# A change to a kernel

A Trainium2 kernel in raw Bass. Each change is traced through the code before it is run; then its result is given, and at the end why.

## The inputs

From the reference program:

~~~python
kernel_name = 'mk_recurrent_d1_jaxref_r8_8d5eb6'
~~~

The reference program's inputs, by name, type and shape:

~~~text
L0_attn_hidden_states: float32 [2, 1024, 512]
L0_attn_W_in: float32 [2048, 512]
L0_attn_conv_w: float32 [1024, 4]
L0_attn_conv_b: float32 [1024]
L0_attn_W_x: float32 [64, 1024]
L0_attn_W_dt: float32 [1024, 32]
L0_attn_b_dt: float32 [1024]
L0_attn_A_log: float32 [1024, 16]
L0_attn_D: float32 [1024]
L0_attn_W_out: float32 [512, 1024]
L0_ffn_gate_w: float32 [512, 8]
L0_ffn_expert_w: float32 [8, 512, 512]
~~~

## The kernel

This version passes the check below. Parts that the changes do not touch are left out, as marked.

~~~python
from contextlib import ExitStack
import concourse.bass as bass
from concourse import mybir
F32 = mybir.dt.float32
I32 = mybir.dt.int32
ALU = mybir.AluOpType
ACT = mybir.ActivationFunctionType
AX_X = mybir.AxisListType.X
P = 128
BATCH, SEQ, H = 2, 1024, 512
D_IN, N, K, R, E = 1024, 16, 4, 32, 8
TOK = BATCH * SEQ
TC = 512
NCH = TOK // TC
PER_ROW = SEQ // TC
NT = D_IN // P
HK = H // P
TT = TC // P
NG = 4
NQ = N // NG
CH = P // NG
NR = P // CH
UNITS = NR * NQ
# ... lines 24 to 26 left out
LNEXP, SILU = "natural_log_exp_and_others", "silu_and_others"
TILES = NCH * NT
QUADS = NQ * TILES
RING = 4
REP = 16 * NR
RT = SEQ // P
SLOTS = 2 * RT + E - 1
ROWS = SLOTS * P
# ... lines 35 to 40 stand in the diff
    return SLOT_STEPS.get(NT * (c % PER_ROW) + t, (None, None))
def early_x(c, t):
    return EARLY_X.get(t) if c < NCH - 1 else None
# ... lines 44 to 47 left out
def on_pool(m):
    return m % NQ in POOL_QUADS.get(m // NQ % (PER_ROW * NT), ())
def dve_pairs(m):
    return m - pool_pairs(m)
def kept_states(m):
    c, rest = divmod(m, NQ * NT)
    kept = 2 * NQ * NT * ((c + 1) // 2)
    return kept + (2 * rest if c % PER_ROW < PER_ROW - 1 else 0)
def scan_moe(nc, x, wx_in, wg_in, wdt_in, wxp, wring, gate_w, means, a_log, conv_w, conv_b, d_skip,
             token_ids, route_consts, bc_dram, rep_rows, xn_rows, xnT_rows, order, slot_rows, s_rows, out):
    with ExitStack() as ctx:
# ... lines 59 to 62 left out
        def sem(name):
            return ctx.enter_context(nc.semaphore(name))
        xnT = sb("xnT", 2, HK, TC)
        w_out = sb("w_out", NT, H)
        drive = sb("drive", RING, NR, TC)
        rep = sb("rep", 2, NR, 2, TC)
        w_ring = sb("w_ring", 2, HK, H)
        w_x = sb("w_x", HK, P)
        w_g = sb("w_g", HK, P)
        w_dt = sb("w_dt", NT, P)
        w_ssm = sb("w_ssm", NT, SSM)
        w_gate = sb("w_gate", HK, CH)
        mean_w = sb("mean_w", SSM)
        eps = sb("eps", 1)
        xy = sb("xy", 2, NT, TC)
        gate = sb("gate", TC)
        moe = sb("moe", TT, H)
        b_all, c_all = sb("b_all", NQ, TC), sb("c_all", NQ, TC)
        x_pad = sb("x_pad", TC + K - 1)
        halo = sb("halo", NT, K - 1)
        no_halo = sb("no_halo", K - 1)
        t_e, t_w, t_l = sb("t_e", TC), sb("t_w", TC), sb("t_l", TC)
        dtu = sb("dtu", 2, TC)
        dt, u = dtu[:, 0, :], dtu[:, 1, :]
        dt_in = sb("dt_in", TC)
        x_slot = sb("x_slot", H)
        xT_slot = sb("xT_slot", HK, P)
# ... lines 90 to 93 left out
        cw, cb, dsk = sb("cw", NT * K), sb("cb", NT), sb("dsk", NT)
# ... lines 95 to 100 left out
        e_row = sb("e_row", BATCH * SLOTS, dtype=I32)
        slot_tok = sb("slot_tok", BATCH * SLOTS, dtype=I32)
        spare = [moe[:, i, :] for i in range(TT)]
        ident_i, stats, mv = spare[0][:, 0:P], spare[1][:, 0:96], spare[1][:, 96:128]
        stats, mv = stats.rearrange("p (k f) -> p k f", f=6), mv.rearrange("p (k f) -> p k f", f=2)
        nv, nl, nr, nt_, m1 = (spare[1][:, 128 + 16 * k:144 + 16 * k] for k in range(5))
        logit, rank, cmp_ = (spare[2][:, 128 * k:128 * (k + 1)].rearrange("p (t e) -> p t e", e=E) for k in range(3))
        first, both, pos = (spare[0][:, 128 * k:128 * (k + 1)].rearrange("p (t e) -> p t e", e=E) for k in (1, 2, 3))
        ahead, sel = (spare[1][:, 128 * k:128 * (k + 1)].rearrange("p (t e) -> p t e", e=E) for k in (2, 3))
        count, tiles, tile0, tile1 = (spare[2][:, 384 + 16 * k:400 + 16 * k].rearrange("p (b e) -> p b e", e=E)
                                      for k in range(4))
        consts = spare[3][:, 0:2 * P + SLOTS]
        before, ones, slot_no = consts[:, 0:P], consts[:, P:2 * P], consts[:, 2 * P:2 * P + SLOTS]
        r1, r2, e1, e2, e_no = (spare[3][:, lo:lo + n] for lo, n in ((288, 16), (304, 16), (320, 16), (336, 16), (352, BATCH * SLOTS)))
        logit_T, past = res, res[:, 0:BATCH * SLOTS * E].rearrange("p (b j e) -> p b j e", j=SLOTS, e=E)
        x_in = rep[:, :, :, :, :].rearrange("p a r k t -> p (a r k) t")
        x_w = drive[:, 0:2, :, :].rearrange("p s r t -> p (s r) t")
        later_xnT = xy[:, 1, :, :].rearrange("p (c k) t -> p c k t", k=HK)
        second = [x_slot[:, :], xT_slot[:, :, :].rearrange("p k m -> p (k m)"), y_slot[:, :], res[:, :]]
# ... lines 120 to 126 stand in the diff
            return (x_ps[:, :], dt_ps[:, :], f_ps[:, :], sc[:, 0, :])[i]
        def gate_bank(c, t):
            return x_ps if t == NT - 1 and c < NCH - 1 else dt_ps
        def residual(c, i):
# ... lines 131 to 136 stand in the diff
        s_wx, s_wg = sem("s_wx"), sem("s_wg")
        s_wdt = sem("s_wdt")
        s_dtu = sem("s_dtu")
        s_wr = [sem(f"s_wr{s}") for s in range(2)]
        s_bc0 = sem("s_bc0")
        s_b = [sem(f"s_b{q}") for q in range(NQ)]
        s_c = [sem(f"s_c{q}") for q in range(NQ)]
        s_rep = [sem(f"s_rep{a}") for a in range(2)]
        s_wo = sem("s_wo")
# ... lines 146 to 154 left out
        xn_ok = sem("xn_ok")
        tr_mm, tr_ev = sem("tr_mm"), sem("tr_ev")
        lgT_mm, lgT_ok, lg_mm = sem("lgT_mm"), sem("lgT_ok"), sem("lg_mm")
        lg_d, lg_e = sem("lg_d"), sem("lg_e")
        pick_ok, pos_mm = sem("pick_ok"), sem("pos_mm")
        slot_ok, prob_ok = sem("slot_ok"), sem("prob_ok")
        tok_zero = sem("tok_zero")
        s_zero, s_xn = sem("s_zero"), sem("s_xn")
        s_scat, s_list = [sem(f"s_scat{b}") for b in range(BATCH)], sem("s_list")
# ... lines 164 to 169 left out
        x_mm, x_ev = sem("x_mm"), sem("x_ev")
        pad_ok, tap_ok, halo_ok = sem("pad_ok"), sem("tap_ok"), sem("halo_ok")
        conv_ok, x_ok = sem("conv_ok"), sem("x_ok")
# ... lines 173 to 178 left out
        decay_ok, drive_ok, scan_ok = sem("decay_ok"), sem("drive_ok"), sem("scan_ok")
# ... lines 180 to 186 left out
        x_t = x.rearrange("(n p) h -> n p h", p=P)
        out_t = out.rearrange("(n p) h -> n p h", p=P)
        w_rows = wring.rearrange("e p k m -> (e p) k m")
        block = ctx.enter_context(nc.Block())
        def column(t, q, r):
            return t * UNITS + q * NR + r
        def low_done(eng, m):
            if on_pool(m):
# ... lines 195 to 205 stand in the diff
            for dst, src in ((a_neg[:, :], a_log), (w_ssm[:, :, :], wxp), (w_gate[:, :, :], gate_w),
                             (cw[:, :], conv_w), (cb[:, :], conv_b), (dsk[:, :], d_skip),
                             (mean_w[0:SSM, :], means), (tok_ids[:, :], token_ids),
                             (consts[:, :], route_consts)):
                sp.dma_start(dst, src).then_inc(s_const, 16)
            for g in range(1, NCH):
                for i in range(TT):
                    sp.dma_start(x_in[:, g * TT + i, :], x_t[g * TT + i]).then_inc(s_x[g], 16)
# ... lines 214 to 217 left out
            def load_w_x(j):
                if j > NT:
                    sp.wait_ge(x_mm, j)
# ... lines 221 to 225 left out
            for b in range(BATCH):
                sp.dma_start(order[b].rearrange("(p j) o -> p (j o)", p=P),
                             slot_tok[:, SLOTS * b:SLOTS * (b + 1)]).then_inc(s_zero, 16)
            for k in range(16):
                sp.wait_ge(xn_ok, k + 1)
                sp.dma_start(xn_rows[P * k:P * (k + 1), :], x_in[:, k, :]).then_inc(s_xn, 16)
            for c in range(2, NCH):
                sp.wait_ge(tr_ev, TT * (c + 1))
                sp.dma_start(xnT_rows[c - 2], later_xnT[:, c - 2, :, :]).then_inc(s_stage, 16)
            def load_order(b):
                sp.wait_ge(s_scat[b], 16 * 2 * RT)
# ... lines 237 to 239 left out
            def load_expert(b, j):
# ... lines 241 to 244 left out
                row = sp.value_load(e_row[0:1, SLOTS * b + j:SLOTS * b + j + 1], min_val=0, max_val=P * (E - 1))
# ... lines 246 to 249 left out
                sp.dma_start(xnT[:, c % 2, :, :], xnT_rows[c - 2]).then_inc(s_xnT, 16)
            def spread(k):
# ... lines 252 to 258 stand in the diff
                                 rows.broadcast_to([CH, NG, 2 * TC])).then_inc(s_rep[k % 2], 16)
            def store_rows(c):
                sp.wait_ge(dtin_ok, c + 1)
                sp.dma_start(bc_dram[c], dt_in[R:R + 2 * N, :]).then_inc(s_bc0, 16)
            def spread_rows(c, q, k, dst, done):
                rows = bc_dram[c, k:k + N, :].rearrange("(o g q) t -> q o g t", o=1, q=NQ)[q]
                sp.dma_start(dst[:, q, :], rows.broadcast_to([CH, NG, TC])).then_inc(done[q], 16)
            def spread_b(c, q):
# ... lines 267 to 273 stand in the diff
                    m = NQ * (NT * c - 1) + q
                    low_done(sp, m)
# ... lines 276 to 284 left out
                sp.wait_ge(s_keep, 16 * TT * (b + 1))
                sp.dma_start(w_ring[:, 0, :, :], s_rows[b].rearrange("(i p) h -> p i h", p=P)).then_inc(s_s, 16)
# ... lines 287 to 293 stand in the diff
                    sp.wait_ge(o_add, TT * c)
                sp.dma_start(w_ring[:, 1, :, :], rows).then_inc(s_res[c], 16)
            store_rows(0)
            for q in range(NQ):
                spread_b(0, q)
            sp.wait_ge(s_xn, 16 * 16)
            sp.wait_ge(tr_mm, 16)
# ... lines 301 to 312 stand in the diff
                    load_residual(c - 1)
                if chunk_end:
                    store_rows(c + 1)
                    for q in range(NQ):
# ... lines 317 to 360 left out
        def _(pool):
# ... lines 362 to 366 left out
            def put_in_order(b, lo, hi):
                for k in range(RT * b + lo, RT * b + hi):
# ... lines 369 to 374 stand in the diff
                m = SLOTS * b + j
                if b and j == 0:
# ... lines 377 to 383 left out
            def gather_pairs(c, lo, hi):
                b = c // PER_ROW
                if lo == 0:
# ... lines 387 to 389 left out
                for i in range(lo, hi):
# ... lines 391 to 396 left out
            def drives(m):
                n, q = divmod(m, NQ)
                if n >= TILES:
                    return
                c, t = divmod(n, NT)
                if m >= RING:
                    pool.wait_ge(sum_ok, m - RING + 1)
                if q == 0:
                    rep_landed(pool, n)
                if t == 0:
                    pool.wait_ge(s_b[q], 16 * (c + 1))
                pool.tensor_tensor(drive[:, m % RING, :, :], rep[:, n % 2, :, 1, :],
                                   b_all[:, q:q + 1, :].broadcast_to([P, NR, TC]), ALU.mult).then_inc(drive_ok, 1)
            def low_products(m):
                n, q = divmod(m, NQ)
# ... lines 412 to 414 left out
                pool.wait_ge(scan_ok, NR * m + 2)
# ... lines 416 to 419 left out
                pool.tensor_tensor(drive[:, m % RING, 0:2, :], drive[:, m % RING, 0:2, :],
                                   c_all[:, q:q + 1, :].broadcast_to([P, 2, TC]), ALU.mult).then_inc(pool_ok, 1)
            def add_residual(c, i):
                k = TT * c + i
# ... lines 424 to 434 stand in the diff
                b, even = c // PER_ROW, c % PER_ROW == 0
                first_slot, second_slot = slots_at(c, t)
                after_odd, after_even = c and even and t == 0, not even and t == NT - 2
                added = c - 1 if (c and even and t == 1) or (not even and t == NT - 1) else None
                drives(NQ * n + 2)
                low_products(NQ * n)
# ... lines 441 to 466 stand in the diff
                    if not even:
                        add_residual(added, 3)
# ... lines 469 to 471 left out
            for i in range(TT):
                add_residual(NCH - 1, i)
# ... lines 474 to 479 stand in the diff
                ins.then_inc(act_link, 1)
                act.wait_ge(act_link, links[0])
            def copy_transposed(tiles):
                for k in tiles:
                    act.wait_ge(tr_mm, k + 1)
                    c, j = divmod(k, TT)
                    to = xnT[:, c, :, :] if c < 2 else later_xnT[:, c - 2, :, :]
                    act.copy(to[:, :, P * j:P * (j + 1)],
# ... lines 488 to 505 stand in the diff
                act.activation(xy[:, c % 2, t, :], xy[:, c % 2, t, :], ACT.Silu).then_inc(x_ok, 1)
            act.wait_ge(ln_v, 1)
            link(act.activation(nl[:, 0:TT], nv[:, 0:TT], ACT.Ln))
            act.activation(nr[:, 0:TT], nl[:, 0:TT], ACT.Exp, scale=-0.5).then_inc(ln_r, 1)
            act.wait_ge(s_const, 16 * 9)
# ... lines 511 to 532 stand in the diff
                    act.wait_ge(dt_ok, k)
                act.activation(t_e[:, :], dt_ps[:, :], ACT.Abs).then_inc(abs_ok, 1)
                act.wait_ge(abs_ok, k + 1)
                act.activation(t_e[:, :], t_e[:, :], ACT.Exp, scale=-1.0).then_inc(exp_ok, 1)
                act.wait_ge(exp_ok, k + 1)
                act.activation(t_w[:, :], t_e[:, :], ACT.Identity, bias=1.0)
                act.activation(t_l[:, :], t_e[:, :], ACT.Ln, bias=1.0).then_inc(ln_ok, 1)
            def keep_dt(k):
# ... lines 541 to 543 left out
                act.copy(dt, dt_ps[:, :]).then_inc(dt_cp, 1)
            def keep_states(m, h):
                n, q = divmod(m, NQ)
# ... lines 547 to 549 left out
                lo = column(t, q, 2 * h)
                if h == 0 and on_pool(m):
                    last = drive[:, m % RING, 0:2, TC - 1]
                else:
                    last = sc[:, 2 * h:2 * h + 2, TC - 1]
                act.activation(state[:, lo:lo + 2], last, ACT.Copy).then_inc(state_ok, 1)
            def decays(m, h):
                n, q = divmod(m, NQ)
# ... lines 558 to 560 left out
                if m:
                    if h:
                        act.wait_ge(high_ok, m)
                    elif on_pool(m - 1):
                        act.wait_ge(scan_ok, NR * (m - 1) + 2)
# ... lines 566 to 572 left out
                for r in (2 * h, 2 * h + 1):
                    lo = column(t, q, r)
                    act.activation(sc[:, r, :], rep[:, n % 2, r, 0, :], ACT.Exp,
                                   scale=a_neg[:, lo:lo + 1]).then_inc(decay_ok, 1)
            def copy_slot_T(b, j):
# ... lines 578 to 585 left out
                act.copy(xT_slot[:, :, :], f_ps[:, :].rearrange("p (k t) -> p k t", k=HK)).then_inc(xt_ev, 1)
            def copy_slot_y(b, j):
# ... lines 588 to 595 left out
                act.copy(y_slot[:, :], f_ps[:, :]).then_inc(f_ev, 1)
# ... lines 597 to 602 left out
            def copy_out(c, i):
# ... lines 604 to 606 left out
                act.copy(moe[:, i, :], x_ps[:, :]).then_inc(s_ev, 1)
# ... lines 608 to 611 left out
            def keep_rows(k):
                act.wait_ge(dt_cp, k + 1)
                act.wait_ge(dt_ok, k + 1)
                if k >= 2:
                    rep_landed(act, k - 2)
                act.dma_start(rep_rows[k % 2], dtu[:, :, :].rearrange("p k t -> p (k t)")).then_inc(s_dtu, 16)
            def diagonal(n):
                if n:
                    act.wait_ge(skip_mm, n)
                act.activation(diag[:, :], ident[:, :], ACT.Copy, scale=dsk[:, n % NT:n % NT + 1]).then_inc(diag_ok, 1)
# ... lines 622 to 627 left out
            def scale_first(c):
                if c == 0:
                    act.wait_ge(prob_ok, 1)
                for i in range(TT):
                    act.wait_ge(s_pair[i], 16 * 2 * (c + 1))
                    act.activation(moe[:, i, :], moe[:, i, :], ACT.Copy,
                                   scale=p1[:, TT * c + i:TT * c + i + 1]).then_inc(scaled, 1)
            def silu_moe(c, lo, hi):
                act.wait_ge(comb_ok, TT * c + hi)
                act.activation(moe[:, lo:hi, :], moe[:, lo:hi, :], ACT.Silu).then_inc(moe_ok, hi - lo)
# ... lines 638 to 642 left out
            def rms_root(c):
                act.wait_ge(mean_mm, c + 1)
# ... lines 645 to 655 stand in the diff
                c, t = divmod(n, NT)
                m = NQ * n
# ... lines 658 to 672 left out
                if t < NT - 1:
                    keep_rows(n + 1)
# ... lines 675 to 678 left out
                if early is not None:
                    copy_x(NT * (c + 1) + early)
# ... lines 681 to 684 left out
                if chunk_end:
                    keep_rows(n + 1)
                decays(m + 2, 0)
                act.preload_act_table_set(SILU)
                if left is not None:
                    silu_x(NT * (c + 1) + left)
# ... lines 691 to 718 left out
            act.preload_act_table_set(SILU)
# ... lines 720 to 722 left out
        def _(dve):
# ... lines 724 to 728 left out
            def newton(v, r, t):
                link(dve.tensor_tensor(t, v, r, ALU.mult))
                link(dve.tensor_tensor(t, t, r, ALU.mult))
                link(dve.tensor_scalar(t, t, -0.5, 1.5, ALU.mult, ALU.add))
                link(dve.tensor_tensor(r, r, t, ALU.mult))
# ... lines 734 to 737 left out
            def variances(chunks):
                for g in chunks:
                    dve.wait_ge(s_x[g], 16 * TT)
                    for k in range(g * TT, (g + 1) * TT):
                        dve.bn_stats(stats[:, k, :], x_in[:, k, :]).then_inc(dve_link, 1)
                        links[0] += 1
                dve.wait_ge(dve_link, links[0])
                lo, hi = chunks[0] * TT, (chunks[-1] + 1) * TT
                for k in range(lo, hi):
                    dve.bn_aggr(mv[:, k, :], stats[:, k, :]).then_inc(dve_link, 1)
# ... lines 748 to 768 stand in the diff
                    dve.wait_ge(lg_mm, 1)
                    link(dve.tensor_copy(logit[:, :, :].rearrange(per_chunk, j=TT),
                                         sc[:, 3, :].rearrange("p (j c f) -> p c j f", c=NCH, f=CH)[:, :, :, 0:E]))
                    link(dve.tensor_reduce(m1, logit[:, :, :], AX_X, ALU.max))
                    link(dve.memset(rank[:, :, :], 0.0))
                for e in range(lo, hi):
                    if e:
                        dve.tensor_tensor(cmp_[:, :, 0:e], logit[:, :, e:e + 1].broadcast_to([P, 16, e]),
                                          logit[:, :, 0:e], ALU.is_gt).then_inc(dve_link, 1)
                        links[0] += 1
                    dve.tensor_tensor(cmp_[:, :, e:E], logit[:, :, e:e + 1].broadcast_to([P, 16, E - e]),
                                      logit[:, :, e:E], ALU.is_ge).then_inc(dve_link, 1)
                    links[0] += 1
                    dve.wait_ge(dve_link, links[0])
                    link(dve.tensor_tensor(rank[:, :, :], rank[:, :, :], cmp_[:, :, :], ALU.add))
                if hi < E:
                    return
                link(dve.tensor_tensor(logit[:, :, :], logit[:, :, :],
                                       m1.rearrange("p (t o) -> p t o", o=1).broadcast_to([P, 16, E]),
                                       ALU.subtract))
                dve.sem_inc(lg_d, 1)
                link(dve.tensor_scalar(first[:, :, :], rank[:, :, :], 1.0, None, ALU.is_le))
                link(dve.tensor_scalar(both[:, :, :], rank[:, :, :], 2.0, None, ALU.is_le))
                dve.sem_inc(pick_ok, 1)
            def route_rows():
                dve.wait_ge(pos_mm, 1)
                earlier = y_ps[:, 0:128].rearrange("p (t e) -> p t e", e=E)
                in_tile = y_ps[:, 128:256].rearrange("p (b j e) -> p b j e", j=RT, e=E)
                ah = ahead[:, :, :].rearrange(per_row, j=RT)
                link(dve.memset(ahead[:, :, :], 0.0))
                for j in range(1, RT):
                    link(dve.tensor_tensor(ah[:, :, j, :], ah[:, :, j - 1, :], in_tile[:, :, j - 1, :], ALU.add))
                link(dve.tensor_tensor(count[:, :, :], ah[:, :, RT - 1, :], in_tile[:, :, RT - 1, :], ALU.add))
                link(dve.tensor_scalar(tiles[:, :, :], count[:, :, :], 0.0, None, ALU.is_gt))
                for j in range(1, RT):
                    link(dve.scalar_tensor_tensor(out=tiles[:, :, :], in0=count[:, :, :], scalar=float(P * j),
                                                  in1=tiles[:, :, :], op0=ALU.is_gt, op1=ALU.add))
                link(dve.memset(tile0[:, :, :], 0.0))
                for e in range(1, E):
                    link(dve.tensor_tensor(tile0[:, :, e], tile0[:, :, e - 1], tiles[:, :, e - 1], ALU.add))
                link(dve.tensor_tensor(tile1[:, :, :], tile0[:, :, :], tiles[:, :, :], ALU.add))
                link(dve.tensor_tensor(pos[:, :, :], ahead[:, :, :], earlier, ALU.add))
                for b in range(BATCH):
                    link(dve.scalar_tensor_tensor(out=pos[:, RT * b:RT * (b + 1), :],
                                                  in0=tile0[:, b:b + 1, :].broadcast_to([P, RT, E]), scalar=float(P),
                                                  in1=pos[:, RT * b:RT * (b + 1), :], op0=ALU.mult, op1=ALU.add))
                link(dve.tensor_tensor(both[:, :, :], both[:, :, :], first[:, :, :], ALU.subtract))
                for pick, r, row in ((first, r1, row1), (both, r2, row2)):
                    link(dve.tensor_tensor(sel[:, :, :], pick[:, :, :], pos[:, :, :], ALU.mult))
                    link(dve.tensor_reduce(r, sel[:, :, :], AX_X, ALU.add))
                    link(dve.tensor_copy(row[:, :], r))
                for b in range(BATCH):
                    link(dve.tensor_tensor(past[:, b, :, :], tile1[:, b:b + 1, :].broadcast_to([P, SLOTS, E]),
                                           slot_no.rearrange("p (j o) -> p j o", o=1).broadcast_to([P, SLOTS, E]),
                                           ALU.is_le))
                link(dve.tensor_reduce(e_no, past.rearrange("p b j e -> p (b j) e"), AX_X, ALU.add))
                link(dve.tensor_scalar(e_no, e_no, float(E - 1), float(P), ALU.min, ALU.mult))
                link(dve.tensor_copy(e_row[:, :], e_no))
                dve.sem_inc(slot_ok, 1)
            def route_weights():
                dve.wait_ge(lg_e, 1)
                for pick, e_sum in ((first, e1), (both, e2)):
                    link(dve.tensor_tensor(sel[:, :, :], pick[:, :, :], logit[:, :, :], ALU.mult))
# ... lines 832 to 834 left out
                link(dve.tensor_tensor(p1[:, :], e1, r1, ALU.mult))
                dve.tensor_tensor(p2[:, :], e2, r1, ALU.mult).then_inc(prob_ok, 1)
            def convolve(j):
                c, t = divmod(j, NT)
                dve.wait_ge(tap_ok, j + 1)
                if c == 1:
                    dve.wait_ge(s_stage, 16 * (NCH - 2))
                    dve.wait_ge(lgT_mm, 1)
# ... lines 843 to 849 stand in the diff
                        link(tap)
# ... lines 851 to 864 stand in the diff
                link(dve.scalar_tensor_tensor(out=dt_ps[:, :], in0=dt_ps[:, :], scalar=0.0, in1=t_e[:, :],
                                              op0=ALU.max, op1=ALU.add))
                link(dve.scalar_tensor_tensor(out=dt_ps[:, :], in0=t_w[:, :], scalar=-1.0, in1=dt_ps[:, :],
                                              op0=ALU.add, op1=ALU.subtract))
                dve.tensor_tensor(dt_ps[:, :], t_l[:, :], dt_ps[:, :], ALU.subtract).then_inc(sp_ok, 1)
# ... lines 870 to 873 left out
                dve.tensor_tensor(u, dt_ps[:, :], xy[:, c % 2, t, :], ALU.mult).then_inc(dt_ok, 1)
            def scans(m, h):
# ... lines 876 to 882 stand in the diff
                for r in (2 * h, 2 * h + 1):
                    lo = column(t, q, r)
                    to = drive[:, m % RING, r, :] if h == 0 and on_pool(m) else sc[:, r, :]
                    dve.wait_ge(decay_ok, NR * m + r + 1)
                    dve.tensor_tensor_scan(to, sc[:, r, :], drive[:, m % RING, r, :],
                                           state[:, lo:lo + 1] if follows else 0.0,
                                           ALU.mult, ALU.add).then_inc(scan_ok, 1)
            def products(m, h):
                n, q = divmod(m, NQ)
                c, t = divmod(n, NT)
                dve.wait_ge(scan_ok, NR * m + 2 * h + 2)
                if t == 0:
                    dve.wait_ge(s_c[q], 16 * (c + 1))
                dve.tensor_tensor(drive[:, m % RING, 2 * h:2 * h + 2, :], sc[:, 2 * h:2 * h + 2, :],
                                  c_all[:, q:q + 1, :].broadcast_to([P, 2, TC]),
                                  ALU.mult).then_inc(high_ok if h else low_ok, 1)
# ... lines 899 to 905 left out
            def gate_tile(n):
                c, t = divmod(n, NT)
                dve.wait_ge(sum_ok, NQ * (n + 1))
                dve.wait_ge(g_ok, n + 1)
                dve.tensor_tensor(xy[:, c % 2, t, :], y_ps[:, :], gate[:, :], ALU.mult).then_inc(gated, 1)
            def combine(c):
                for i in range(TT):
                    k = TT * c + i
                    dve.wait_ge(scaled, k + 1)
                    dve.scalar_tensor_tensor(out=moe[:, i, :], in0=second[i], scalar=p2[:, k:k + 1], in1=moe[:, i, :],
                                             op0=ALU.mult, op1=ALU.add).then_inc(comb_ok, 1)
            def out_tile(c, i):
# ... lines 918 to 923 left out
                dve.tensor_tensor(moe[:, i, :], s_part, moe[:, i, :], ALU.mult).then_inc(o_mul, 1)
            def rms(c):
                dve.wait_ge(ssm_r, c + 1)
                r, mean, tmp = t_w[0:SSM, :], x_ps[0:SSM, :], t_l[0:SSM, :]
                link(dve.scalar_tensor_tensor(out=mean, in0=mean, scalar=RMS_EPS, in1=r, op0=ALU.add, op1=ALU.mult))
                link(dve.tensor_tensor(mean, mean, r, ALU.mult))
                link(dve.scalar_tensor_tensor(out=tmp, in0=mean, scalar=-3.0, in1=r, op0=ALU.add, op1=ALU.mult))
                if c:
                    dve.wait_ge(s_bc0, 16 * c)
# ... lines 933 to 941 stand in the diff
                early, late = early_x(c, t), late_x(c, t)
                chunk_end = t == NT - 1 and c < NCH - 1
# ... lines 944 to 955 left out
                if early is not None:
                    convolve(NT * (c + 1) + early)
# ... lines 958 to 964 left out
                if late is not None:
                    convolve(NT * (c + 1) + late)
# ... lines 967 to 989 left out
        def _(pe):
            pe.wait_ge(id_ok, 1)
            def transposes(tiles):
                for k in tiles:
                    pe.wait_ge(xn_ok, k + 1)
                    if k >= 2:
                        pe.wait_ge(tr_ev, k - 1)
                    for h in range(HK):
                        last = pe.transpose(sc[:, k % 2, P * h:P * (h + 1)], x_in[:, k, P * h:P * (h + 1)],
                                            ident[:, :])
                    last.then_inc(tr_mm, 1)
            def router_logits():
                for h in range(HK):
                    for c in range(NCH):
                        last = pe.matmul(f_ps[CH * c:CH * (c + 1), :], w_gate[:, h, :],
                                         xn_part(c, h), start=(h == 0), stop=(h == HK - 1))
                last.then_inc(lgT_mm, 1)
            def turn_logits():
                pe.wait_ge(lgT_ok, 1)
                for j in range(TT):
                    last = pe.transpose(sc[:, 3, P * j:P * (j + 1)], logit_T[:, P * j:P * (j + 1)], ident[:, :])
                last.then_inc(lg_mm, 1)
            def count_pairs():
                pe.wait_ge(pick_ok, 1)
                for k, m in enumerate((before, ones)):
                    last = pe.matmul(y_ps[:, P * k:P * (k + 1)], m, both[:, :, :].rearrange("p t e -> p (t e)"),
                                     start=True, stop=True)
                last.then_inc(pos_mm, 1)
            def project_x(j, w):
                c, t = divmod(j, NT)
                for h in range(HK):
                    last = pe.matmul(x_bank(j), w(h), xnT[:, c % 2, h, :],
                                     start=(h == 0), stop=(h == HK - 1))
                last.then_inc(x_mm, 1)
            def next_x(j):
                c, t = divmod(j, NT)
                pe.wait_ge(s_wx, 16 * (j - NT + 1))
                pe.wait_ge(conv_ok, j)
# ... lines 1028 to 1036 left out
            def add_ssm(c, t):
                pe.wait_ge(x_ok, NT * c + t + 1)
                mm = pe.matmul(dt_ps[0:SSM, :], w_ssm[:, t, :], xy[:, c % 2, t, :], start=(t == 0), stop=(t == NT - 1))
                if t == NT - 1:
                    mm.then_inc(ssm_mm, 1)
            def means_of(c):
                pe.wait_ge(sq_ok, c + 1)
                pe.wait_ge(x_ok, NT * (c + 1))
                pe.matmul(x_ps[0:SSM, :], mean_w[0:SSM, :], t_e[0:SSM, :], start=True, stop=True).then_inc(mean_mm, 1)
# ... lines 1046 to 1093 left out
            def skip(n):
# ... lines 1095 to 1098 left out
                pe.matmul(y_ps[:, :], diag[:, :], xy[:, c % 2, t, :], start=True, stop=False).then_inc(skip_mm, 1)
            def sums(m):
                low_done(pe, m)
                pe.wait_ge(high_ok, m + 1)
                for r in range(NR):
                    last = pe.matmul(y_ps[CH * r:CH * (r + 1), :], stack[:, :], drive[:, m % RING, r, :],
                                     start=False, stop=(m % NQ == NQ - 1))
                last.then_inc(sum_ok, 1)
            def out_tile(c, i, lo=0, hi=NT):
                k, b = TT * c + i, c // PER_ROW
                if k == 0:
                    pe.wait_ge(s_wo, 16 * 2)
                pe.wait_ge(gated, NT * c + hi)
# ... lines 1112 to 1123 left out
                elif lo == 0:
# ... lines 1125 to 1130 left out
                    else:
                        low_done(pe, QUADS - 1)
                bank = x_ps[:, :] if c % PER_ROW == 0 else out_bank(c, i)
                for t in range(lo, hi):
                    last = pe.matmul(bank, xy[:, c % 2, t, P * i:P * (i + 1)], w_out[:, t, :],
                                     start=(t == 0), stop=(t == NT - 1))
                if hi == NT:
                    last.then_inc(o_mm, 1)
            transposes(range(TT))
            pe.wait_ge(s_const, 16 * 9)
# ... lines 1141 to 1165 stand in the diff
                m = NQ * n
                b, even = c // PER_ROW, c % PER_ROW == 0
# ... lines 1168 to 1188 left out
                if rms_tile:
                    pe.wait_ge(g_ok, n + 1)
                    for s in range(NT):
                        add_ssm(c + 1, s)
# ... lines 1193 to 1218 left out
def kernel(**inputs):
# ... lines 1220 to 1231 left out
    for lo, count in ((0, R), (R, N), (R + N, N)):
# ... lines 1233 to 1239 left out
    w_out = v["W_out"].T.reshape(2, HK, P, H).transpose(0, 2, 1, 3)
# ... lines 1241 to 1271 left out
~~~

## The check

Each version is built for the chip and then run in the instruction-level simulator with its race detector on. The run must end, and the outputs must be finite and agree with the reference within bounds. A version can fail by a data race, a semaphore race, a deadlock, NaN or inf, wrong values, a read of memory that it has not written, or a refusal by the build. The simulator fills memory that was never written with NaN and refuses most reads of bytes that still belong to an earlier tile. The race detector takes semaphore waits and drains, with what follows from them, as order. Queue order serves between TensorE's matmuls and transposes, except in the row-tile case below; on another engine it does not order a compute instruction's write after an earlier compute instruction's read, whatever the distance. It also counts as data races, when nothing orders them, two engines on one PSUM bank and 32-partition quadrant, reads included; two matmuls from different row tiles of one tiling mode into one bank and quadrant; and two Pool instructions in which different Q7 cores both read or both write the same 16 partitions, the cores being counted from each operand's start partition. A wait on an engine's compute instruction covers its earlier compute instructions. Most reads of SBUF or PSUM bytes last written under another tensor's name are refused, padding included.

## Change 1, to the kernel above

~~~diff
--- before.py
+++ after.py
@@ -35,6 +35,7 @@
 POOL_QUADS = {k: (0, 1, 2) if 1 < k < 14 else () for k in range(16)}
 SLOT_STEPS = {2: (None, 0), 3: (1, 2), 4: (3, 4), 5: (5, 6), 6: (7, 8), 7: (9, 10),
               8: (11, 12), 9: (13, 14), 10: (15, 16), 11: (17, 18), 12: (19, 20), 13: (21, 22)}
+TURNS = {2: range(4, 6), 3: range(6, 8), 4: range(8, 10), 5: range(10, 12), 6: range(12, 14), 7: range(14, 16)}
 EARLY_X = {3: 1, 4: 3, 5: 5, 6: 7}
 LATE_X = {2: 0, 3: 2, 4: 4, 5: 6}
 def slots_at(c, t):
@@ -120,7 +121,11 @@
         sc = ps("sc_ps", NR, TC)
         y_ps, x_ps, dt_ps, f_ps = ps("y_ps", TC), ps("x_ps", TC), ps("dt_ps", TC), ps("f_ps", TC)
         def x_bank(j):
-            return sc[:, 2, :] if j < NT and j % 2 else x_ps[:, :]
+            return (x_ps[:, :], sc[:, 2, :], sc[:, 3, :])[j % 3] if j < NT else x_ps[:, :]
+        def padded(j):
+            if j >= NT or j % 3 == 0:
+                return x_pad[:, :]
+            return drive[:, 1 + j % 3, 0:2, :].rearrange("p r t -> p (r t)")[:, 0:TC + K - 1]
         def out_bank(c, i):
             if c < NCH - 1:
                 return x_ps[:, :] if i % 2 == 0 else f_ps[:, :]
@@ -131,6 +136,7 @@
             return w_ring[:, 1, i, :] if c < NCH - 1 else b_all[:, i, :]
         def xn_part(c, h):
             return xnT[:, c, h, :] if c < 2 else later_xnT[:, c - 2, h, :]
+        first_ok = sem("first_ok")
         s_const = sem("s_const")
         s_x = [sem(f"s_x{g}") for g in range(NCH)]
         s_xw = sem("s_xw")
@@ -195,11 +201,15 @@
                 eng.wait_ge(pool_ok, pool_pairs(m + 1))
             else:
                 eng.wait_ge(low_ok, dve_pairs(m + 1))
+        def drives_done(eng, count):
+            eng.wait_ge(first_ok, 1)
+            if count > 1:
+                eng.wait_ge(drive_ok, count - 1)
         def rep_landed(eng, k):
             eng.wait_ge(s_rep[k % 2], REP * (k // 2 + 1))
         @block.sync
         def _(sp):
-            for i in range(TT):
+            for i in range(TT // 2):
                 sp.dma_start(x_in[:, i, :], x_t[i]).then_inc(s_x[0], 16)
             sp.dma_start(x_w[:, :, :].rearrange("p t (k m) -> p t k m", k=HK),
                          wx_in.rearrange("t p k m -> p t k m")).then_inc(s_xw, 16)
@@ -252,7 +262,7 @@
                 sp.wait_ge(s_dtu, 16 * (k + 1))
                 if k >= 2:
                     sp.wait_ge(decay_ok, UNITS * (k - 1))
-                    sp.wait_ge(drive_ok, NQ * (k - 1))
+                    drives_done(sp, NQ * (k - 1))
                 for r in range(NR):
                     rows = rep_rows[k % 2, CH * r:CH * (r + 1), :].rearrange("c (o f) -> c o f", o=1)
                     sp.dma_start(rep[:, k % 2, r, :, :].rearrange("p k t -> p (k t)"),
@@ -267,7 +277,7 @@
                 if q == 0:
                     sp.wait_ge(s_bc0, 16 * (c + 1))
                 if c:
-                    sp.wait_ge(drive_ok, NQ * (NT * c - 1) + q + 1)
+                    drives_done(sp, NQ * (NT * c - 1) + q + 1)
                 spread_rows(c, q, 0, b_all, s_b)
             def spread_c(c, q):
                 if c:
@@ -287,7 +297,7 @@
             def load_residual(c):
                 rows = x[TC * c:TC * (c + 1), :].rearrange("(i p) h -> p i h", p=P)
                 if c == NCH - 1:
-                    sp.wait_ge(drive_ok, QUADS)
+                    drives_done(sp, QUADS)
                     sp.dma_start(b_all[:, :, :], rows).then_inc(s_res[c], 16)
                     return
                 if c % PER_ROW:
@@ -301,12 +311,13 @@
             spread(0)
             for q in range(NQ):
                 spread_c(0, q)
-            for half in range(2):
-                sp.dma_start(w_out[:, HK * half:HK * (half + 1), :], wring[E + half]).then_inc(s_wo, 16)
             for n in range(TILES):
                 c, t = divmod(n, NT)
                 b, even = c // PER_ROW, c % PER_ROW == 0
                 first_slot, second_slot = slots_at(c, t)
+                if n == 3:
+                    for half in range(2):
+                        sp.dma_start(w_out[:, HK * half:HK * (half + 1), :], wring[E + half]).then_inc(s_wo, 16)
                 chunk_end = t == NT - 1 and c < NCH - 1
                 if not even and t == NT - 2:
                     load_kept(c - 1)
@@ -369,6 +380,12 @@
                     for row in (row1, row2):
                         pool.indirect_dma_start(order[b][:, :], bass.IndirectOffsetOnAxis(ap=row[:, k:k + 1], axis=0),
                                                 tok_ids[:, k:k + 1], None).then_inc(s_scat[b], 16)
+            def puts_at(n, q):
+                if n < 2:
+                    return 0, NQ * n + q, NQ * n + q + 1
+                if n < 6 and q in (0, 2):
+                    return 1, 2 * (n - 2) + q // 2, 2 * (n - 2) + q // 2 + 1
+                return 0, 0, 0
             def gather_slot(b, j):
                 if j is None:
                     return
@@ -424,11 +441,7 @@
                 pool.wait_ge(o_mul, k + 1)
                 pool.wait_ge(s_res[c], 16)
                 pool.tensor_tensor(moe[:, i, :], moe[:, i, :], residual(c, i), ALU.add).then_inc(o_add, 1)
-            pool.wait_ge(slot_ok, 1)
-            pool.wait_ge(s_const, 16 * 9)
-            pool.wait_ge(s_zero, 16 * BATCH)
-            pool.wait_ge(x_mm, NT)
-            drives(0)
+            pool.wait_ge(conv_ok, NT)
             drives(1)
             for n in range(TILES):
                 c, t = divmod(n, NT)
@@ -441,26 +454,26 @@
                 if after_odd or after_even:
                     gather_pairs(c - 1, 0, 2)
                 if n == 0:
-                    put_in_order(0, 0, 4)
-                if 1 <= n <= 4:
-                    put_in_order(1, 2 * n - 2, 2 * n - 1)
+                    pool.wait_ge(slot_ok, 1)
+                    pool.wait_ge(s_const, 16 * 9)
+                    pool.wait_ge(s_zero, 16 * BATCH)
+                put_in_order(*puts_at(n, 0))
                 gather_slot(b, second_slot)
                 drives(NQ * n + 3)
                 low_products(NQ * n + 1)
                 if after_odd or after_even:
                     gather_pairs(c - 1, 2, TT)
-                if n == 0:
-                    put_in_order(0, 4, RT)
-                if 1 <= n <= 4:
-                    put_in_order(1, 2 * n - 1, 2 * n)
+                put_in_order(*puts_at(n, 1))
                 drives(NQ * n + 4)
                 low_products(NQ * n + 2)
+                put_in_order(*puts_at(n, 2))
                 if added is not None:
                     add_residual(added, 0)
                 if c and even and t == 2:
                     add_residual(c - 1, 3)
                 drives(NQ * n + 5)
                 low_products(NQ * n + 3)
+                put_in_order(*puts_at(n, 3))
                 if added is not None:
                     add_residual(added, 1)
                     add_residual(added, 2)
@@ -474,6 +487,8 @@
         @block.scalar
         def _(act):
             links = [0]
+            for i in range(TT // 2, TT):
+                act.dma_start(x_in[:, i, :], x_t[i]).then_inc(s_x[0], 16)
             act.preload_act_table_set(LNEXP)
             def link(ins):
                 links[0] += 1
@@ -488,18 +503,19 @@
                              sc[:, k % 2, :].rearrange("p (k t) -> p k t", k=HK)).then_inc(tr_ev, 1)
             def copy_x(j):
                 c, t = divmod(j, NT)
-                if j:
-                    act.wait_ge(conv_ok, j)
-                    act.wait_ge(halo_ok, j)
+                kept = j - 2 if j < NT else j
+                if kept > 0:
+                    act.wait_ge(conv_ok, kept)
+                    act.wait_ge(halo_ok, kept)
                 pad = halo[:, t, :] if c % PER_ROW else no_halo[:, :]
-                act.activation(x_pad[:, 0:K - 1], pad, ACT.Copy).then_inc(pad_ok, 1)
+                act.activation(padded(j)[:, 0:K - 1], pad, ACT.Copy).then_inc(pad_ok, 1)
                 act.wait_ge(x_mm, j + 1)
-                act.copy(x_pad[:, K - 1:], x_bank(j)).then_inc(x_ev, 1)
+                act.copy(padded(j)[:, K - 1:], x_bank(j)).then_inc(x_ev, 1)
                 act.wait_ge(pad_ok, j + 1)
                 act.wait_ge(x_ev, j + 1)
-                act.activation(x_bank(j), x_pad[:, 0:TC], ACT.Identity, scale=cw[:, t * K:t * K + 1],
+                act.activation(x_bank(j), padded(j)[:, 0:TC], ACT.Identity, scale=cw[:, t * K:t * K + 1],
                                bias=cb[:, t:t + 1]).then_inc(tap_ok, 1)
-                act.activation(halo[:, t, :], x_pad[:, TC:TC + K - 1], ACT.Copy).then_inc(halo_ok, 1)
+                act.activation(halo[:, t, :], padded(j)[:, TC:TC + K - 1], ACT.Copy).then_inc(halo_ok, 1)
             def silu_x(j):
                 c, t = divmod(j, NT)
                 act.wait_ge(conv_ok, j + 1)
@@ -511,22 +527,19 @@
             act.activation(a_neg[:, :], a_neg[:, :], ACT.Exp).then_inc(a_exp, 1)
             copy_transposed(range(TT))
             copy_x(0)
+            copy_x(1)
             act.wait_ge(ln_v, 2)
             link(act.activation(nl[:, TT:], nv[:, TT:], ACT.Ln))
             act.activation(nr[:, TT:], nl[:, TT:], ACT.Exp, scale=-0.5).then_inc(ln_r, 1)
             act.preload_act_table_set(SILU)
-            copy_transposed(range(TT, NCH * TT))
             silu_x(0)
-            copy_x(1)
-            silu_x(1)
+            for t in range(2, NT):
+                copy_x(t)
+                copy_transposed(TURNS[t])
+                silu_x(t - 1)
             act.wait_ge(lgT_mm, 1)
             act.copy(logit_T[:, :], f_ps[:, :]).then_inc(lgT_ok, 1)
-            for t in range(2, NT):
-                copy_x(t)
-                silu_x(t)
-            act.preload_act_table_set(LNEXP)
-            act.wait_ge(lg_d, 1)
-            act.activation(logit[:, :, :], logit[:, :, :], ACT.Exp).then_inc(lg_e, 1)
+            silu_x(NT - 1)
             def softplus(k):
                 act.wait_ge(dt_mm, k + 1)
                 if k:
@@ -645,11 +658,14 @@
                 link(act.activation(t_w[0:SSM, :], x_ps[0:SSM, :], ACT.Ln, bias=eps[0:SSM, 0:1]))
                 act.activation(t_w[0:SSM, :], t_w[0:SSM, :], ACT.Exp, scale=-0.5).then_inc(ssm_r, 1)
             rms(0)
+            act.preload_act_table_set(LNEXP)
             rms_root(0)
             softplus(0)
             keep_dt(0)
+            keep_rows(0)
+            act.wait_ge(lg_d, 1)
+            act.activation(logit[:, :, :], logit[:, :, :], ACT.Exp).then_inc(lg_e, 1)
             softplus(1)
-            keep_rows(0)
             act.wait_ge(a_ok, 1)
             decays(0, 0)
             for n in range(TILES):
@@ -748,21 +764,22 @@
                     links[0] += 1
                 dve.wait_ge(dve_link, links[0])
                 dve.tensor_scalar(nv[:, lo:hi], mv[:, lo:hi, 1], LN_EPS, None, ALU.add).then_inc(ln_v, 1)
-            def normalise(count, lo, hi):
+            def normalise(tiles):
+                for k in tiles:
+                    dve.tensor_scalar(x_in[:, k, :], x_in[:, k, :], mv[:, k, 0:1], nr[:, k:k + 1],
+                                      ALU.subtract, ALU.mult).then_inc(xn_ok, 1)
+            def roots(count, lo, hi):
                 dve.wait_ge(ln_r, count)
                 newton(nv[:, lo:hi], nr[:, lo:hi], nt_[:, lo:hi])
-                for k in range(lo, hi):
-                    dve.tensor_scalar(x_in[:, k, :], x_in[:, k, :], mv[:, k, 0:1], nr[:, k:k + 1],
-                                      ALU.subtract, ALU.mult).then_inc(xn_ok, 1)
             variances([0])
-            normalise(1, 0, TT)
+            roots(1, 0, TT)
+            normalise(range(TT))
             dve.wait_ge(id_ok, 1)
             link(dve.tensor_reduce(stack[:, :], ident[:, :].rearrange("p (c g) -> p c g", g=NG), AX_X, ALU.add))
             dve.sem_inc(stack_ok, 1)
             dve.wait_ge(a_exp, 1)
             dve.tensor_scalar(a_neg[:, :], a_neg[:, :], -1.0, None, ALU.mult).then_inc(a_ok, 1)
             variances(list(range(1, NCH)))
-            normalise(2, TT, NCH * TT)
             per_chunk, per_row = "p (c j) e -> p c j e", "p (b j) e -> p b j e"
             def route_ranks(lo, hi):
                 if lo == 0:
@@ -843,7 +860,7 @@
                 if c >= 2:
                     dve.wait_ge(o_mm, TT * (c - 1))
                 for k in range(1, K):
-                    tap = dve.scalar_tensor_tensor(out=x_bank(j) if k < K - 1 else xy[:, c % 2, t, :], in0=x_pad[:, k:k + TC],
+                    tap = dve.scalar_tensor_tensor(out=x_bank(j) if k < K - 1 else xy[:, c % 2, t, :], in0=padded(j)[:, k:k + TC],
                                                    scalar=cw[:, t * K + k:t * K + k + 1], in1=x_bank(j),
                                                    op0=ALU.mult, op1=ALU.add)
                     if k < K - 1:
@@ -851,14 +868,14 @@
                     else:
                         tap.then_inc(conv_ok, 1)
             dve.wait_ge(dve_link, links[0])
-            for j in range(3):
-                convolve(j)
-            route_ranks(0, E // 2)
-            convolve(3)
-            route_ranks(E // 2, E)
-            for j in range(4, NT):
-                convolve(j)
-            route_rows()
+            convolve(0)
+            roots(2, TT, NCH * TT)
+            normalise(TURNS[2])
+            convolve(1)
+            for t in range(2, NT):
+                if t + 1 in TURNS:
+                    normalise(TURNS[t + 1])
+                convolve(t)
             def step_sizes(k):
                 c, t = divmod(k, NT)
                 dve.wait_ge(ln_ok, k + 1)
@@ -876,7 +893,7 @@
                 n, q = divmod(m, NQ)
                 c, t = divmod(n, NT)
                 if h == 0:
-                    dve.wait_ge(drive_ok, m + 1)
+                    drives_done(dve, m + 1)
                 follows = c % PER_ROW > 0
                 if follows:
                     dve.wait_ge(state_ok, kept_states(m - NQ * NT) + h + 1)
@@ -933,9 +950,17 @@
                     dve.wait_ge(dt_mm, NT * c)
                 dve.scalar_tensor_tensor(out=dt_in[0:SSM, :], in0=tmp, scalar=-0.5, in1=dt_ps[0:SSM, :],
                                          op0=ALU.mult, op1=ALU.mult).then_inc(dtin_ok, 1)
+            route_ranks(0, E // 2)
             rms(0)
+            route_ranks(E // 2, E)
             step_sizes(0)
+            route_rows()
             route_weights()
+            rep_landed(dve, 0)
+            dve.wait_ge(s_b[0], 16)
+            dve.wait_ge(conv_ok, NT)
+            dve.tensor_tensor(drive[:, 0, :, :], rep[:, 0, :, 1, :],
+                              b_all[:, 0:1, :].broadcast_to([P, NR, TC]), ALU.mult).then_inc(first_ok, 1)
             for n in range(TILES):
                 c, t = divmod(n, NT)
                 m = NQ * n
@@ -1141,25 +1166,22 @@
             pe.wait_ge(s_xw, 16)
             pe.wait_ge(tr_ev, TT)
             for t in range(NT):
-                if t == 1:
-                    project_x(t, lambda h: x_w[:, t, P * h:P * (h + 1)])
-                    transposes(range(TT, NCH * TT))
-                    pe.wait_ge(tr_ev, NCH * TT)
-                    add_ssm(0, 0)
-                    router_logits()
-                    continue
+                if t >= 3:
+                    pe.wait_ge(conv_ok, t - 2)
+                project_x(t, lambda h: x_w[:, t, P * h:P * (h + 1)])
                 if t >= 2:
-                    pe.wait_ge(conv_ok, t - 1)
-                project_x(t, lambda h: x_w[:, t, P * h:P * (h + 1)])
-                if t:
-                    add_ssm(0, t - 1)
-                if t == 2:
-                    turn_logits()
-            count_pairs()
+                    transposes(TURNS[t])
+                    add_ssm(0, t - 2)
+            add_ssm(0, NT - 2)
+            pe.wait_ge(tr_ev, NCH * TT)
+            router_logits()
             add_ssm(0, NT - 1)
+            turn_logits()
             means_of(0)
             step_sizes(0)
+            count_pairs()
             step_sizes(1)
+            pe.wait_ge(slot_ok, 1)
             pe.wait_ge(stack_ok, 1)
             for n in range(TILES):
                 c, t = divmod(n, NT)
~~~

### Trace

1. Hunks, in order.
- TURNS: transpose tiles 4..15, two per step 2..7.
- x_bank/padded: first-chunk projections rotate over x_ps, sc[2], sc[3]; padded inputs sit in x_pad and drive slots 2 and 3.
- first_ok: new semaphore.
- drives_done: replaces drive_ok counts by first_ok plus count-1.
- sync loads: x tiles 0,1 on SP, tiles 2,3 on ACT, both on s_x[0].
- spread, spread_b, load_residual: use drives_done.
- w_out load: moved to n == 3.
- puts_at: spreads the scatters over quads.
- Pool prologue: waits conv_ok NT, drops drives(0), keeps drives(1); the slot_ok, s_const and s_zero waits move into n == 0.
- ACT: copy_x on padded; reordered transposes, silus and logit Exp.
- DVE: normalise split, convolutions interleaved, routing placed around rms(0), drive 0 computed with first_ok.
- PE: reordered prologue and a slot_ok wait.

2. x_bank and padded. j%3 gives banks x_ps, sc2, sc3. `drive[:, 1 + j % 3, 0:2, :]` gives slot 2 for j=1,4,7 and slot 3 for j=2,5. NR is 4, so two rows hold 1024 elements and TC+K-1 = 515 fit. x_w covers `drive[:, 0:2, :, :]`, slots 0 and 1, so there is no overlap. Every read of padded(j) follows the pad and copy writes through pad_ok, x_ev and tap_ok. The bytes keep the name drive.

3. Reuse after three steps. PE at t=3 writes x_ps after `pe.wait_ge(conv_ok, t - 2)`, that is 1, so convolution 0 has ended. t=4 waits for 2 before sc2, and t=7 waits for 5 before sc2 again. In copy_x(3), kept is 1, so x_pad is free of tap 0 and halo 0. copy_x(7) waits 5 for slot 2, last used by j=4. Both close by the kept counts.

4. Transposes write sc[0] and sc[1], while the convolutions use x_ps, sc2 and sc3: different banks. turn_logits writes sc[3] after add_ssm(0,7), which waits x_ok 8, hence silu(7) and conv_ok 8. This closes.

5. Does the prologue deadlock? DVE: convolve(0) needs tap 1; roots(2) needs ln_r 2, which ACT issues after copy_x(1), which needs x_mm 2. PE projects t=0,1,2 without needing TURNS[2]. At t=2 PE waits xn_ok 5 and 6, supplied by normalise(TURNS[2]). ACT copy_x(2) needs only x_mm 3; copy_transposed(4,5) follows the transposes, and silu_x(1) needs conv_ok 2, issued before convolve(2). A middle trip, t=5: PE waits conv_ok 3; DVE normalises tiles 10 and 11 (TURNS[5]) on its trip t=4, before convolve(4). At t=7 no further normalise follows. No cycle.

6. Tail. ACT waits lgT_mm after silu_x(6); router_logits follows add_ssm(0,6), which needs x_ok 7. ACT then copies logits and runs silu_x(7). DVE route_ranks waits lg_mm, which turn_logits gives after lgT_ok. ssm_r leads to rms(0), then dt products, then softplus(0). count_pairs needs pick_ok from route_ranks(E // 2, E), which precedes step_sizes(0) on DVE. route_rows waits pos_mm. ACT waits lg_d after keep_rows(0), and lg_d precedes lg_e. No cycle shows.

7. s_x[0] gets 16*4 from two queues and is waited only at `16 * TT`, the full total, so a DMA's partial increments cannot mislead it. This closes.

8. drives_done. drive_ok now counts drives 1, 2, ...; count C means C-1 Pool drives plus first_ok. With scans at m=0: first_ok alone; at m=1: drive_ok 1. Consistent.

9. DVE drive 0. `rep_landed(dve, 0)`, `dve.wait_ge(s_b[0], 16)` and conv_ok NT precede the read of rep slot 0 and the write of drive slot 0. x_w reads have ended, because conv_ok 8 follows x_mm 8 through tap_ok. This one is ordered.

10. Pool drive 1. The prologue is now
`pool.wait_ge(conv_ok, NT)`
`drives(1)`.
In drives, m=1 gives n=0, q=1, c=0, t=0. `if m >= RING` is not taken. `if q == 0: rep_landed(pool, n)` is not taken. `pool.wait_ge(s_b[q], 16 * (c + 1))` waits s_b[1] at 16. Then it reads `rep[:, 0, :, 1, :]`. Before the change, drives(0) ran first with q == 0 and waited s_rep[0] at REP on Pool's behalf; removing it removes that wait. Does another wait stand in?

11. s_b[1] comes from spread_b(0, 1). SP issues store_rows(0), then spread_b for q=0..3, then waits s_xn and tr_mm, and only then `spread(0)`, which loads rep slot 0. So s_b[1] reaching 16 says nothing about the later DMAs into rep; the Trainium skill's DMA page gives only the DMA's own completion semaphore as order. conv_ok 8 is earlier still, since the dt path behind s_dtu comes after the convolutions. first_ok would carry the wait, but drives does not wait on it.

12. Could the hidden lines 362 to 366 of the Pool block order it? A rep_landed(0) wait there is not printed; these lines stand before drives(1) and the visible code adds none. Since the passing code had its s_rep[0] wait inside drives(0), nothing required one there.

13. Next trips. drives(2) at n=0 has q=2, again with no rep wait, only s_b[2]. Before drives(3) Pool waits slot_ok, which DVE gives in route_rows, ahead of its own `rep_landed(dve, 0)`, so slot_ok does not cover rep either. low_products(0) sits between drives(2) and drives(3), but tile 0 is not in POOL_QUADS' range 2..13, so the on_pool choice leaves it to DVE. Pool first waits on rep at drives(4), for slot 1.

14. Bytes touched: rep slot 0 doubles as `x_in`. Until spread(0) lands it holds normalised x, so drives(1) can multiply old rows with B while 16-count DMAs write the same bytes. The read and the DMA writes are in no order. The values would also be wrong, finite ones.

15. Drive slot 2 and the last halo. ACT reads padded(7) for halo after tap_ok 8; conv_ok 8 does not cover that. But drives(2) waits s_b[2], which follows s_bc0, dtin_ok and ssm_r, an ACT increment after halo 7. A wait on a compute instruction covers its engine's earlier compute instructions, so this closes. Slot 3's last reader, j=5, is older still.

16. Scatters. puts_at at n=0,1 covers k 0..7, while row 0 needs RT = 8; at n=2..5 with q 0 and 2 row 1 gets 0..7. Each runs after slot_ok at n=0. The counts agree.

17. Weighing. The banks, counts and wait cycles close. The fault is Pool's reads of rep slot 0 in drives(1) and drives(2) with no s_rep[0] wait, beside DMA writes issued by a queue that signals Pool before it issues them. No path of waits joins the two, so the forecast is that the race detector reports a data race on rep, ahead of any comparison of values.

Verdict before the run: it fails with a data race (chance of passing: 4 in 100).

### Result

The version failed with a data race.

~~~text
RaceCondition: Single-core race (core 0)
WRITE(rep) without proper synchronization with prior op READ(rep) which is Pool instruction #10, but this WRITE is only synchronized with Pool instructions through #8. The current op is SDMA packets on HWDGE queue of SP (qSPDynamicHW) engines 0,1,2,3,4,5,6,7,8,9,10,11,12,13,14,15 (#52 on engine 0).
Prior Instruction I-1331 :  PL TensorTensor wait:S[s_b2]>=16 out=[dt.float32@drive_set+4096:[[8192, 128], [1, 2048]]] in=[dt.float32@rep_set+512:[[8192, 128], [1024, 4], [1, 512]], dt.float32@b_all_set+1024:[[2048, 128], [0, 4], [1, 512]]] op=AluOpType.mult  update:S[drive_ok]++1
Current Instruction I-128 :  SP DMACopy wait:S[s_dtu]>=16 out=[dt.float32@rep_set:[[8192, 128], [1, 1], [1, 1024]]] in=[dt.float32@rep_rows_set:[[1024, 32], [0, 4], [1, 1024]]] queue=qSPDynamicHW mode=Copy oob_is_err=True cce_op=AluOpType.bypass single_packet=False ant_dge_precooked=False  update:S[s_rep0]+=16
~~~

## Trying a fix

Steps 10 to 14 found this. Pool #10, waiting on s_b2, is `drives(2)`; the current DMA is `spread(0)`, adding to s_rep0. Removing `drives(0)` lost Pool's slot 0 wait, which `drives(1)`, `drives(2)` and `drives(3)` need. One wait before `drives(1)` serves all three.

~~~diff
--- before.py
+++ after.py
@@ -443,4 +443,5 @@
                 pool.tensor_tensor(moe[:, i, :], moe[:, i, :], residual(c, i), ALU.add).then_inc(o_add, 1)
             pool.wait_ge(conv_ok, NT)
+            rep_landed(pool, 0)
             drives(1)
             for n in range(TILES):
~~~

The wait for `REP` on s_rep[0] puts all four DMAs of `spread(0)` before Pool's reads of slot 0. It should close no cycle: `keep_rows(0)`, s_xn and tr_mm need none of these drives, and `first_ok` stays with DVE. Later refills are held by `drives_done`. What remains is a fault hidden behind this one, perhaps in the delayed scatters against left-out SP lines, or in the reordered prologue. That risk is moderate. Chance of passing: 80 in 100.

The patched version passed the check.

The patched version passed, so the wait on `s_rep[0]` covers Pool's three reads of slot 0; it was not run on a chip. It cures the fault and adds no order beyond what those reads need. DVE keeps drive 0 and the change stays whole. Nothing is given up except that Pool's first drive cannot precede the landing of its rows. No other printed place shows the slip. The change's other hunks passed together, none tested alone.

## Why change 1 failed

The rule is the race detector's: a compute instruction's read and a DMA's write of the same bytes need waits or drains that join them. The Trainium skill's DMA page agrees that the DMA's own full count shows its data landed. Before the change, the wait under `if q == 0:` in `drives(0)` protected the rest of tile 0's drives on Pool. A chip would be harmed: Pool could multiply the old normalised x, or half-written rows, with B (not run).

The trace in hindsight. The forecast was right. Steps 10 and 11 decided it, and step 13 found the drive that the message caught. Step 17 names drives 1 and 2, though step 13's own facts leave `drives(3)` uncovered as well. Step 12 rested on left-out Pool lines; the message settles that no wait there ordered Pool's read after the DMAs of `spread(0)`. The pass of the patched version bears out, for the simulator, the bank rotation, padded slots, prologue order and counts of steps 2 to 9, and step 16. Step 15 rests on the printed waits and not on that pass, since the added wait on `s_rep[0]`, which follows ACT's `keep_rows(0)`, would order the last halo read as well. No second fault showed.

To carry over. When a change takes an item of a group off an engine, check whether that item carried a wait that the engine's remaining items relied on.
